# A change to a kernel

A Trainium2 kernel in raw Bass. Each change is traced through the code before it is run; then its result is given, and at the end why.

## The inputs

The reference program's inputs, by name, type and shape:

~~~text
x: float32 [64, 64, 128]
ctx_2048: float32 [64, 64, 256]
L0_xattn_w_qkv: float32 [384, 128]
L0_xattn_w_proj: float32 [128, 128]
L0_xattn_b_proj: float32 [128]
L0_ffn_router_w: float32 [8, 128]
L0_ffn_actor_w1: float32 [50, 128]
L0_ffn_actor_b1: float32 [50]
L0_ffn_actor_w2: float32 [6, 50]
L0_ffn_actor_b2: float32 [6]
L0_ffn_gate_w: float32 [8, 336, 128]
L0_ffn_up_w: float32 [8, 336, 128]
L0_ffn_down_w: float32 [8, 128, 336]
L1_xattn_Wq: float32 [128, 1024]
L1_xattn_Wkv: float32 [256, 2048]
L1_xattn_null_kv: float32 [2, 64]
L1_xattn_Wout: float32 [1024, 128]
L1_xattn_ln_scale: float32 [128]
L1_xattn_ln_bias: float32 [128]
L1_ffn_norm_weight: float32 [128]
L1_ffn_router_w: float32 [8, 128]
L1_ffn_sw1: float32 [128, 512]
L1_ffn_sb1: float32 [512]
L1_ffn_sw2: float32 [512, 128]
L1_ffn_sb2: float32 [128]
L1_ffn_ew1: float32 [8, 128, 512]
L1_ffn_eb1: float32 [8, 512]
L1_ffn_ew2: float32 [8, 512, 128]
L1_ffn_eb2: float32 [8, 128]
~~~

## The kernel

This version passes the check below. Parts that the changes do not touch are left out, as marked.

~~~python
from contextlib import ExitStack, contextmanager
from itertools import product
import numpy as np
import concourse.bass as bass
from concourse import mybir
F32 = mybir.dt.float32
F32R = mybir.dt.float32r
ALU = mybir.AluOpType
ACT = mybir.ActivationFunctionType
AX = mybir.AxisListType
P = 128
B, N, C = 64, 64, 128
UNITS = B * N // P
GROUP = 4
GROUPS = UNITS // GROUP
ROUTED = 5
COLS = GROUP * P
# ... lines 18 to 22 left out
BAND = FOUR * D0
# ... lines 24 to 27 left out
REST = HIDDEN0 - WHOLE * P
MIXED_AFTER = (0, 2, 4, 5, 7)
LN_EPS = 1e-5
ROW = C + 2
REGION = B * N
TILE = 512
TILES = 2 * B * N // TILE + E - 1
def chunk_plan():
    plan, mixed = [], []
    for m in range(len(MIXED_AFTER)):
        parts, at = [], m * P
        while at < (m + 1) * P:
            e, first = at // REST, at % REST
            count = min(REST - first, (m + 1) * P - at)
# ... lines 42 to 49 left out
class Earlier:
    def __init__(self):
        self.sems, self.held = [], ExitStack()
    def clear(self, eng, part=0, parts=1):
        for s in self.sems[part::parts]:
            eng.sem_clear(s)
    def replace(self, sems, held):
        self.held.close()
        self.sems, self.held = sems, held
@contextmanager
def stage(nc, earlier):
    with ExitStack() as ctx:
        taken, held = [], ExitStack()
        ctx.sem = lambda name: taken.append(held.enter_context(nc.semaphore(name))) or taken[-1]
# ... lines 64 to 67 left out
class Mark:
    def __init__(self, ctx, nc, name, per=1):
        self.sem, self.per = ctx.sem(name), per
    def credit(self, eng):
        eng.sem_inc(self.sem, 2 * self.per)
    def at(self, u, j=None):
        return u * self.per + (2 * self.per + (self.per if j is None else j))
class At:
    def __init__(self, k, j, lag, width):
        m = j - lag
        self.u, self.half = width * k + m, width // 2 * k + m // 2
        self.slot, self.slot4 = m % 2, m % 4
def pipeline(units, depth, step, width=2):
    for t in range(units + depth):
        step(lambda lag, t=t: At(t // width, t % width, lag, width), lambda lag, t=t: 0 <= t - lag < units)
def finish_stats(nc, ctx, tag, stats, mean, rstd, rms):
    var = ctx.enter_context(nc.sbuf_tensor(f"{tag}_var", [P, UNITS], F32))
    tmp = ctx.enter_context(nc.sbuf_tensor(f"{tag}_tmp", [P, 2, UNITS], F32))
    root = ctx.enter_context(nc.sbuf_tensor(f"{tag}_root", [P, UNITS], F32))
    chain = ctx.sem(f"{tag}_stat_steps")
    rooted = ctx.sem(f"{tag}_rooted")
    asked = ctx.sem(f"{tag}_root_asked")
    ready = ctx.sem(f"{tag}_stats_ready")
    def vector(dve):
        n = [0]
        def link(ins):
            n[0] += 1
            ins.then_inc(chain, 1)
            dve.wait_ge(chain, n[0])
        even_mean, even_m2 = stats[:, :, 1], stats[:, :, 2]
        odd_mean, odd_m2 = stats[:, :, 4], stats[:, :, 5]
        link(dve.tensor_tensor(mean[:, :], even_mean, odd_mean, ALU.add))
        link(dve.tensor_scalar(mean[:, :], mean[:, :], 0.5, None, ALU.mult))
        link(dve.tensor_tensor(tmp[:, 0, :], even_mean, odd_mean, ALU.subtract))
        link(dve.tensor_tensor(tmp[:, 0, :], tmp[:, 0, :], tmp[:, 0, :], ALU.mult))
        link(dve.tensor_tensor(tmp[:, 1, :], even_m2, odd_m2, ALU.add))
        link(dve.tensor_scalar(tmp[:, 1, :], tmp[:, 1, :], 1.0 / C, None, ALU.mult))
        link(dve.scalar_tensor_tensor(out=var[:, :], in0=tmp[:, 0, :], scalar=0.25, in1=tmp[:, 1, :],
                                      op0=ALU.mult, op1=ALU.add))
        if rms:
            link(dve.tensor_scalar(tmp[:, 0, :], var[:, :], LN_EPS, 1e-8, ALU.add, ALU.mult))
            dve.tensor_tensor(tmp[:, 0, :], tmp[:, 0, :], var[:, :], ALU.add).then_inc(asked, 1)
        else:
            dve.tensor_scalar(tmp[:, 0, :], var[:, :], LN_EPS, None, ALU.add).then_inc(asked, 1)
        dve.wait_ge(rooted, 1)
        dve.reciprocal(rstd[:, :], root[:, :]).then_inc(ready, 1)
    def scalar(act):
# ... lines 115 to 120 stand in the diff
    def __init__(self, nc, ctx, a):
        def split(name, shape):
            return [ctx.enter_context(nc.sbuf_tensor(f"b_{name}_{n}", shape, F32R)) for n in ("hi", "lo")]
        self.w_hi, self.w_lo = split("w", [P, 2, CHUNKS, P])
        self.wd_hi, self.wd_lo = split("wd", [P, CHUNKS, C])
        self.aw_hi, self.aw_lo = split("aw", [P, P])
        self.rw = ctx.enter_context(nc.sbuf_tensor("b_rw", [P, 2, E], F32R))
        flat = lambda t: t.rearrange("p s c -> p (s c)")
        wide = CHUNKS * P
        jobs = []
        for m in range(2):
            jobs += pieces(flat(self.w_hi[:, m, :, :]), flat(self.w_lo[:, m, :, :]), a["b_w"][m], wide // 3)
        jobs += pieces(flat(self.wd_hi[:, :, :]), flat(self.wd_lo[:, :, :]), a["b_wd"], wide // 3)
        jobs += pieces(self.rw[:, 0, :], self.rw[:, 1, :], a["b_rw"]) + pieces(self.aw_hi[:, :], self.aw_lo[:, :], a["b_aw1T"])
# ... lines 135 to 141 stand in the diff
        def ps(name, shape):
            return ctx.enter_context(nc.psum_tensor("a_" + name, shape, F32))
        def sem(name):
            return ctx.sem("a_" + name)
# ... lines 146 to 150 left out
        mean = sb("mean", [P, UNITS])
        rstd = sb("rstd", [P, UNITS])
        xn = sb("xn", [P, 2, C])
# ... lines 154 to 167 left out
        raw_w = sb("raw_w", [P, coming.SLOTS, coming.widest])
# ... lines 169 to 174 left out
        raw_ps = out_ps[:, 0, :, :]
        o_ps = out_ps[:, 1, :, :].rearrange("p g (t c) -> p (g t) c", t=4)
        loaded, first_stats, zeroed, y_begun = sem("loaded"), sem("first_stats"), sem("zeroed"), sem("y_begun")
# ... lines 178 to 183 stand in the diff
        v_in = [sem(f"v_in{s}") for s in range(2)]
        xn_done, biased = mark("xn_done"), mark("biased")
        xnT_ps_done, xnT_done = mark("xnT_ps_done"), mark("xnT_done")
# ... lines 187 to 193 left out
        vec_stats, act_stats, stats_ready = finish_stats(nc, ctx, "a", stats, mean, rstd, False)
        def head_values(t, r=slice(0, P)):
# ... lines 196 to 198 left out
        def raw_of(i):
            src = coming.jobs[i][2]
            return raw_w[0:src.shape[0], i % coming.SLOTS, 0:src.shape[1]]
        block = ctx.block()
        @block.sync
        def _(sp):
# ... lines 205 to 209 left out
            for dst, src in ((wqkv[:, :, :], w_qkvT), (wproj[:, :, :], w_projT), (bias_bc[:, :], b_proj),
                             (ident[:, :], consts["ident"]), (headmask[:, :], consts["headmask"])):
                sp.dma_start(dst, src).then_inc(loaded, 16)
            def step(at, on):
                if on(0):
                    a = at(0)
                    sp.wait_ge(scores_done.sem, scores_done.at(a.u - 2))
                    sp.dma_start(kT[:, a.slot, :, :].rearrange("p b k -> p (b k)")[:, N:3 * N],
                                 ctx_kT[:, bass.ds(a.u * P, P)]).then_inc(k_in[a.slot], 16)
                    sp.wait_ge(cv_done.sem, cv_done.at(a.u - 2))
                    sp.dma_start(cv[:, a.slot, :], ctx_v[:, bass.ds(a.u * P, P)]).then_inc(v_in[a.slot], 16)
# ... lines 221 to 223 left out
                    if not odd and 0 <= i < len(coming.jobs):
                        if i >= coming.SLOTS:
                            sp.wait_ge(w_lo_made, i - coming.SLOTS + 1)
                        sp.dma_start(raw_of(i), coming.jobs[i][2]).then_inc(w_landed[i % coming.SLOTS], 16)
            sp.wait_ge(blanked, 1)
            pipeline(UNITS, DEPTH, step, 4)
            sp.dma_start(rows[E * REGION:, :].rearrange("(p r) f -> p (r f)", p=P), blank[:, :]).then_inc(filled, 16)
            sp.wait_ge(filled, 16 * (UNITS + 1))
        @block.gpsimd
        def _(pool):
# ... lines 234 to 238 left out
            pool.wait_ge(loaded, 5 * 16)
            pool.wait_ge(zeroed, 1)
            def split(u):
                i, low = divmod(u - AFTER, 2)
                if 0 <= i < len(coming.jobs):
                    hi, lo, src = coming.jobs[i]
                    if low:
                        pool.wait_ge(w_hi_made, i + 1)
                        pool.tensor_tensor(lo, raw_of(i), hi.bitcast(F32), ALU.subtract).then_inc(w_lo_made, 1)
                    else:
                        pool.wait_ge(w_landed[i % coming.SLOTS], 16 * (i // coming.SLOTS + 1))
                        pool.tensor_tensor(hi, raw_of(i), zero[0:src.shape[0], 0:1].to_broadcast(list(src.shape)), ALU.subtract
                                           ).then_inc(w_hi_made, 1)
            def step(at, on):
# ... lines 253 to 259 left out
                pool.sem_inc(values_begun, 1)
# ... lines 261 to 264 left out
                pool.wait_ge(xn_done.sem, xn_done.at(u))
# ... lines 266 to 278 left out
        def _(act):
# ... lines 280 to 295 left out
            def queries(a):
                act.wait_ge(qkv_done.sem, qkv_done.at(a.u))
                act.wait_ge(qx_done.sem, qx_done.at(a.u - 2))
                act.activation(qT[:, a.slot, :], in_ps[:, 1, :], ACT.Copy,
                               scale=float(D0) ** -0.5).then_inc(qkv_out.sem, 1)
# ... lines 301 to 313 left out
            def step(at, on):
# ... lines 315 to 329 left out
                if on(0):
                    own_values(at(0))
# ... lines 332 to 343 stand in the diff
                      y_done):
                m.credit(pe)
            pe.wait_ge(loaded, 5 * 16)
            def scores(a):
# ... lines 348 to 351 left out
                for b, t, i in product(range(2), range(2), range(FOUR)):
                    rows = slice(i * BAND, (i + 1) * BAND)
                    m = pe.matmul(score_ps[:, i, b, t, :], qx[rows, a.slot, b, 2 * t:2 * t + 2, :].rearrange("p h q -> p (h q)"),
                                  kT[rows, a.slot, b, :], start=True, stop=True)
# ... lines 356 to 377 left out
            def turn_x(a, old):
                pe.wait_ge(xn_done.sem, xn_done.at(a.u))
                if old:
                    pe.wait_ge(resid_done.sem, resid_done.at(old.u))
                pe.transpose(in_ps[:, 0, :], xn[:, a.slot, :], ident[:, :]).then_inc(xnT_ps_done.sem, 1)
            def turn_outputs(a, new):
# ... lines 384 to 387 left out
                pe.transpose(y_ps, o[:, :, :, :].rearrange("p b r d -> p (b r d)"), ident[:, :]).then_inc(oT_ps_done.sem, 1)
# ... lines 389 to 396 left out
            def project_out(a, new):
# ... lines 398 to 400 left out
                pe.sem_inc(y_begun, 1)
# ... lines 402 to 431 left out
        def _(dve):
            for m in (xn_done, max_done, sub_done, recip_done, o_done, resid_done):
                m.credit(dve)
            for s in range(4):
                dve.wait_ge(x_loaded[s], 16)
                for u in range(s * UNITS // 4, (s + 1) * UNITS // 4):
                    m = dve.bn_stats(stats[:, u, :], x[:, u, :])
            m.then_inc(first_stats, 1)
            dve.wait_ge(first_stats, 1)
            vec_stats(dve)
            dve.wait_ge(stats_ready, 1)
            def shift(a, b):
# ... lines 444 to 447 left out
                dve.wait_ge(max_done.sem, max_done.at(a.u, b + 1))
                dve.wait_ge(probT_ps_done.sem, probT_ps_done.at(a.u - 1, b + 1))
                dve.tensor_tensor(prob[:, b, :, :].rearrange("p (i t) k -> p i t k", t=2), score_ps[:, :, b, :, :],
                                  by_band(top[:, b, :]).unsqueeze(3).to_broadcast([P, FOUR, 2, KEYS0]),
                                  ALU.subtract).then_inc(sub_done.sem, 1)
            def normalise(a, b):
                dve.wait_ge(turned.sem, turned.at(a.u, b + 1))
                if b == 0:
                    dve.wait_ge(oT_ps_done.sem, oT_ps_done.at(a.u - 1))
                dve.reciprocal(recip[:, b, :], o_ps[:, :, D0]).then_inc(recip_done.sem, 1)
# ... lines 458 to 461 left out
            def step(at, on):
                if on(0):
                    a = at(0)
                    dve.wait_ge(xnT_ps_done.sem, xnT_ps_done.at(a.u - 2))
                    dve.tensor_scalar(xn[:, a.slot, :], x[:, bass.ds(a.u, 1), :].rearrange("p a f -> p (a f)"),
                                      mean[:, bass.ds(a.u, 1)], rstd[:, bass.ds(a.u, 1)],
                                      ALU.subtract, ALU.mult).then_inc(xn_done.sem, 1)
                if on(1):
                    shift(at(1), 0)
                if on(2):
                    normalise(at(2), 0)
                if on(1):
# ... lines 474 to 479 stand in the diff
                    dve.wait_ge(y_done.sem, y_done.at(a.u))
                    dve.wait_ge(biased.sem, biased.at(a.u))
# ... lines 482 to 488 stand in the diff
    def __init__(self, ctx, name):
        self.sem = ctx.sem(name)
    def credit(self, eng):
        eng.sem_inc(self.sem, self.AHEAD)
    def at(self, n):
        return self.AHEAD + n
class Routing:
    def __init__(self, nc, ctx):
        def sb(name, shape, dt=F32):
            return ctx.enter_context(nc.sbuf_tensor("route_" + name, shape, dt))
        self.sums = sb("sums", [P, 2, P], F32R)
        self.before = sb("before", [P, E, E])
        self.first_row = sb("first_row", [P, E])
        self.ids = sb("ids", [P, 2, UNITS])
        self.in_group = sb("in_group", [P, E])
        self.seen = sb("seen", [P, E], F32R)
        self.dest = sb("dest", [P, 2, GROUP], mybir.dt.int32)
        self.pay = sb("pay", [P, 2, GROUP, ROW])
class SplitWeights:
    def __init__(self, nc, ctx, tag, jobs, nth, raw=None, slots=3):
        self.jobs, self.slots, self.nth = jobs, slots, nth
        widest = max(src.shape[1] for _, _, src in jobs)
        self.raw = (ctx.enter_context(nc.sbuf_tensor(f"{tag}_raw", [P, self.slots, widest], F32)) if raw is None
                    else raw[:, 0:self.slots * widest].rearrange("p (s n) -> p s n", n=widest))
        self.landed = [ctx.sem(f"{tag}_w_landed{s}") for s in range(self.slots)]
        self.hi_made = ctx.sem(f"{tag}_w_hi")
        self.pool_split, self.dve_split = ctx.sem(f"{tag}_w_pool"), ctx.sem(f"{tag}_w_dve")
    def source(self, i):
        rows, n = self.jobs[i][2].shape
# ... lines 518 to 528 left out
    def scalar(self, act, first, last):
        for i in range(first, last):
            act.wait_ge(self.landed[i % self.slots], 16 * (i // self.slots + 1))
            act.activation(self.jobs[i][0], self.source(i), ACT.Copy).then_inc(self.hi_made, 1)
    def rest(self, eng, first, last, is_pool):
        for i in range(first, last):
            if (i % self.nth == self.nth - 1) == is_pool:
                hi, lo, _ = self.jobs[i]
                eng.wait_ge(self.hi_made, i + 1)
                eng.tensor_tensor(lo, self.source(i), hi.bitcast(F32), ALU.subtract
                                  ).then_inc(self.pool_split if is_pool else self.dve_split, 1)
    def share(self, s, steps):
        n = len(self.jobs)
        return n * s // steps, n * (s + 1) // steps
def pieces(hi, lo, src, most=1024):
# ... lines 544 to 550 stand in the diff
    MATS = 2
    ZG, ZU = 3, 2
    LAG = 4
# ... lines 554 to 557 left out
    TOTAL = GROUPS * S
# ... lines 559 to 573 left out
    with stage(nc, earlier) as ctx:
        def sb(name, shape, dt=F32):
            return ctx.enter_context(nc.sbuf_tensor(tag + name, shape, dt))
        def ps(name, shape):
            return ctx.enter_context(nc.psum_tensor(tag + name, shape, F32))
        def sem(name):
            return ctx.sem(tag + name)
        def tally(name):
# ... lines 582 to 589 stand in the diff
        h_hi, h_lo = (sb(f"h_{n}", [P, HS, COLS], F32R) for n in ("hi", "lo"))
        gw, gm = sb("gw", [P, WS, COLS]), sb("gm", [P, len(mixed_tiles), COLS])
        yT = sb("yT", [P, 2, COLS])
# ... lines 593 to 600 left out
        aw_hi, aw_lo = held.aw_hi, held.aw_lo
# ... lines 602 to 606 left out
        small = ((ab1[:, :], a["b_ab1"]), (aw2[:, :], a["b_aw2T"]), (ab2[:, :], a["b_ab2"]),
                 (kcode[:, :], a["kcode"]), (before[:, :, :], a["before"]))
        zg_ps, zu_ps = ps("zg", [P, ZG, COLS]), ps("zu", [P, ZU, COLS])
# ... lines 610 to 616 stand in the diff
        exp_done, scored, scT_ps_done, scT_done = (tally(n) for n in ("exp", "scored", "scT_ps", "scT"))
        r_step = sem("r_step")
        gate_done, up_done, sg_done, weighed = (tally(n) for n in ("gate", "up", "sg", "weighed"))
        h_done, hi_done, lo_done, down_done = (tally(n) for n in ("h", "hi", "lo", "down"))
        copied, fin_ps_done, resid_done = tally("copied"), tally("fin_ps"), tally("resid")
        stored = sem("stored")
        c_landed = [sem(f"c_landed{s}") for s in range(2)]
# ... lines 624 to 630 stand in the diff
            g, rest = divmod(n - offset, S)
            return g if rest == 0 and 0 <= g < GROUPS else None
        def unit_tiles(g):
# ... lines 634 to 640 left out
        def _(sp):
            for dst, src in small:
                sp.dma_start(dst, src).then_inc(loaded, 16)
            def from_dram(dst, g, e):
                return sp.dma_start(dst, gates[g:g + 1, e, :].to_broadcast([dst.shape[0], COLS]))
            for g in range(GROUPS):
                sp.wait_ge(scT_done.sem, scT_done.at(g + 1))
                sp.dma_start(gates[g, :, :], scT[:, g % 2, :]).then_inc(stored, 16)
                sp.wait_ge(stored, 16 * (g + 1))
                for i in range(len(gate_tiles)):
# ... lines 651 to 658 left out
                    else:
# ... lines 660 to 663 left out
                        for e, _, count in PLAN[s]:
                            from_dram(gm[row:row + count, n, :], g, e).then_inc(gm_in[n], 16)
                            row += count
                for i in range(2 * g, 2 * g + 2):
                    if i < len(coming.jobs):
                        if i >= 2:
                            sp.wait_ge(c_lo_made, 2 * (i - 1))
                        sp.dma_start(coming.raw[:, i % 2, :], coming.jobs[i][2]).then_inc(c_landed[i % 2], 16)
# ... lines 672 to 674 left out
        def _(pool):
# ... lines 676 to 678 left out
            def split(n):
# ... lines 680 to 682 left out
                if 0 <= piece < len(coming.jobs) and rest < 20 and not odd and q < 4:
# ... lines 684 to 686 left out
                    src = coming.raw[:, piece % 2, cols]
                    if low:
                        pool.wait_ge(c_hi_made, 2 * piece + half + 1)
                        pool.tensor_tensor(lo[:, cols], src, hi[:, cols].bitcast(F32), ALU.subtract).then_inc(c_lo_made, 1)
                    else:
                        pool.wait_ge(c_landed[piece % 2], 16 * (piece // 2 + 1))
                        pool.tensor_tensor(hi[:, cols], src, zero[:, 0:1].to_broadcast([P, coming.PIECE]), ALU.subtract
                                           ).then_inc(c_hi_made, 1)
            for n in ticks:
                split(n)
                m = n - 1
                if 0 <= m < TOTAL:
                    pool.wait_ge(hi_done.sem, hi_done.at(m + 1))
                    pool.wait_ge(down_done.sem, down_done.at(m + 1 - HS))
                    pool.tensor_tensor(h_lo[:, m % HS, :], h[:, m % HF, :], h_hi[:, m % HS, :].bitcast(F32), ALU.subtract
                                       ).then_inc(lo_done.sem, 1)
        @block.scalar
# ... lines 704 to 710 stand in the diff
                    act.wait_ge(down_done.sem, down_done.at((g + 1) * S))
                    act.wait_ge(fin_ps_done.sem, fin_ps_done.at(g - 1))
# ... lines 713 to 717 left out
                if 0 <= m < TOTAL:
                    act.wait_ge(h_done.sem, h_done.at(m + 1))
# ... lines 720 to 727 stand in the diff
                        last = act.activation(xn[:, i, :], x[:, u, :], ACT.Identity, scale=rstd[:, u:u + 1],
                                              bias=shift[:, u:u + 1])
                    last.then_inc(xn_done.sem, 1)
                g = due(n, hook["xT"])
                if g is not None:
# ... lines 733 to 736 left out
                if g is not None:
                    act.wait_ge(soft_done.sem, soft_done.at(g + 1))
                    act.activation(probs[:, :, :], probs[:, :, :], ACT.Exp).then_inc(exp_done.sem, 1)
                    act.wait_ge(loaded, 16 * len(small))
                    act.wait_ge(hidden_done.sem, hidden_done.at(g + 1))
                    act.wait_ge(logits_done.sem, logits_done.at(g))
                    act.activation(ah[:, :], t_ps[0:AH, :], ACT.Gelu_apprx_tanh, bias=ab1[:, 0:1]).then_inc(gelu_done.sem, 1)
                g = due(n, hook["scT"])
                if g is not None:
# ... lines 746 to 751 stand in the diff
                      fin_ps_done):
                m.credit(pe)
# ... lines 754 to 774 left out
            for n in ticks:
                g = due(n, hook["xT"])
                if g is not None:
                    pe.wait_ge(xn_done.sem, xn_done.at(g + 1))
# ... lines 779 to 797 left out
                if g is not None:
                    pe.wait_ge(copied.sem, copied.at(g + 1))
                    pe.wait_ge(gelu_done.sem, gelu_done.at(min(g + 3, GROUPS)))
                    pe.wait_ge(scT_done.sem, scT_done.at(min(g + 2, GROUPS)))
# ... lines 802 to 806 left out
                if g is not None:
                    pe.wait_ge(loaded, 16 * len(small))
# ... lines 809 to 815 left out
                if g is not None:
# ... lines 817 to 819 left out
                    for i in range(GROUP):
                        m = pe.transpose(t_ps[0:E, i * P:(i + 1) * P], score[:, i, :], ident[:, :])
# ... lines 822 to 825 left out
                    down(n - LAG)
        @block.vector
# ... lines 828 to 837 stand in the diff
                ins.then_inc(r_step, 1)
                dve.wait_ge(r_step, count[0])
# ... lines 840 to 842 left out
            first = before[:, :, :].unsqueeze(1).to_broadcast([P, GROUP, E, E])
            wide_k = lambda t: t.unsqueeze(2).to_broadcast([P, GROUP, KMAX])
            over = lambda t: t.unsqueeze(1).to_broadcast([P, GROUP, KMAX])
            def softmax(g):
# ... lines 847 to 853 left out
                dve.tensor_tensor(probs[:, :, :], probs[:, :, :], wide(red[:, :]), ALU.subtract).then_inc(soft_done.sem, 1)
            def ranks(g, n):
# ... lines 856 to 860 left out
                if n == 1:
                    if g == 0:
                        dve.wait_ge(loaded, 16 * len(small))
# ... lines 864 to 904 left out
            for n in ticks:
# ... lines 906 to 909 left out
                if g is not None:
                    dve.wait_ge(xhi_done.sem, xhi_done.at(g + 1))
                    dve.wait_ge(up_done.sem, up_done.at((g - 1) * S if g else 0))
                    dve.tensor_tensor(x_lo[:, g % 2, :], t_ps[:, :], x_hi[:, g % 2, :].bitcast(F32),
                                      ALU.subtract).then_inc(xlo_done.sem, 1)
                g = due(n, hook["soft"])
                if g is not None:
                    softmax(g)
                g = due(n, FINISH)
                if g is not None:
# ... lines 920 to 922 left out
                for k, offset in enumerate(hook["ranks"]):
                    g = due(n, offset)
                    if g is not None:
                        ranks(g, k)
                for k, offset in enumerate(hook["choose"]):
# ... lines 928 to 968 stand in the diff
        def split(name, shape):
            return [ctx.enter_context(nc.sbuf_tensor(f"c_{name}_{n}", shape, F32R)) for n in ("hi", "lo")]
        self.wq_hi, self.wq_lo = split("wq", [P, PAIRS, P])
        self.wk_hi, self.wk_lo = split("wk", [P, 2, PAIRS, P])
        self.wv_hi, self.wv_lo = split("wv", [P, 2, H * D1])
        flat = lambda t: t.rearrange("p r c -> p (r c)")
        self.jobs = pieces(flat(self.wq_hi[:, :, :]), flat(self.wq_lo[:, :, :]), a["c_wq"], 2 * self.PIECE)
        for cc in range(2):
            self.jobs += pieces(flat(self.wk_hi[:, cc, :, :]), flat(self.wk_lo[:, cc, :, :]), a["c_wk"][cc], 2 * self.PIECE)
        for cc in range(2):
            self.jobs += pieces(self.wv_hi[:, cc, :], self.wv_lo[:, cc, :], a["c_wv"][cc], 2 * self.PIECE)
        self.raw = raw[:, 0:4 * self.PIECE].rearrange("p (s n) -> p s n", s=2)
def attention1(nc, earlier, x, stats, ident, a, route, dest_rows, held, norms):
    with stage(nc, earlier) as ctx:
        def sb(name, shape, dt=F32):
            return ctx.enter_context(nc.sbuf_tensor("c_" + name, shape, dt))
        def ps(name, shape):
            return ctx.enter_context(nc.psum_tensor("c_" + name, shape, F32))
        def sem(name):
            return ctx.sem("c_" + name)
        def tally(name):
            return Tally(ctx, "c_" + name)
        def split(name, shape):
# ... lines 992 to 1003 left out
        mean, rstd, shift = sb("mean", [P, UNITS]), sb("rstd", [P, UNITS]), sb("shift", [P, UNITS])
        xn = sb("xn", [P, 4, C])
# ... lines 1006 to 1044 left out
        loaded, zeroed, shifted, negated = sem("loaded"), sem("zeroed"), sem("shifted"), sem("negated")
# ... lines 1046 to 1060 left out
        vec_stats, act_stats, stats_ready = finish_stats(nc, ctx, "c_s", stats, mean, rstd, False)
# ... lines 1062 to 1095 left out
        def _(sp):
# ... lines 1097 to 1101 left out
            for dst, src in small:
                sp.dma_start(dst, src).then_inc(loaded, 16)
# ... lines 1104 to 1113 left out
        def _(pool):
# ... lines 1115 to 1118 left out
            def split_context(w):
                if is_unit(w):
# ... lines 1121 to 1124 left out
                    pool.tensor_tensor(c_hi[:, p % 2, :, cols], craw[:, p % 2, :, cols],
                                       zero[:, 0:1].unsqueeze(2).to_broadcast([P, CC, P]), ALU.subtract).then_inc(hi_c.sem, 1)
                    pool.wait_ge(hi_c.sem, hi_c.at(w + 1))
                    pool.tensor_tensor(c_lo[:, p % 2, :, cols], craw[:, p % 2, :, cols],
                                       c_hi[:, p % 2, :, cols].bitcast(F32), ALU.subtract).then_inc(lo_c.sem, 1)
            def scale(w, i):
# ... lines 1131 to 1136 left out
            def scale_y(w):
                if is_unit(w) and w % GROUP == GROUP - 1 and w < UNITS - 1:
# ... lines 1139 to 1141 left out
                    pool.wait_ge(loaded, 16 * len(small))
# ... lines 1143 to 1151 left out
            def compare(g):
# ... lines 1153 to 1156 left out
                pool.tensor_tensor(ge[:, :, :, :], by_j, by_e, ALU.subtract).then_inc(compared.sem, 1)
# ... lines 1158 to 1164 left out
            def route_on_pool(n):
                if n == 0:
# ... lines 1167 to 1169 left out
                    pool.tensor_tensor(route.sums[:, :, :].rearrange("p n f -> p (n f)"), sums_raw,
                                       zero[:, 0:1].to_broadcast([P, 2 * P]), ALU.subtract).then_inc(rw_made, 1)
# ... lines 1172 to 1194 left out
        def _(act):
# ... lines 1196 to 1199 left out
            def normalise(w):
                if is_unit(w):
                    act.wait_ge(shifted, 1)
                    act.wait_ge(turned_x.sem, turned_x.at(w - 3))
                    act.activation(xn[:, w % 4, :], x[:, w, :], ACT.Identity, scale=rstd[:, w:w + 1],
                                   bias=shift[:, w:w + 1]).then_inc(normed.sem, 1)
# ... lines 1206 to 1211 left out
            def queries_out(u, i):
                if is_qk(u):
# ... lines 1214 to 1216 left out
                    act.activation(qx[:, p % 2, r:r + 2, :].rearrange("p r t -> p (r t)"), p_ps[:, i, :], ACT.Copy,
                                   scale=float(D1) ** -0.5).then_inc(q_out.sem, 1)
            def keys_out(u, i):
                if is_qk(u):
# ... lines 1221 to 1224 left out
                    act.activation(kx[:, p % 2, r:r + 2, :].rearrange("p r t -> p (r t)"), p_ps[:, i, :], ACT.Identity,
                                   bias=less_nk[:, 0:1]).then_inc(k_out.sem, 1)
            def null_prob(w):
                if is_unit(w):
                    act.wait_ge(clipped.sem, clipped.at(w + 1))
                    act.wait_ge(added.sem, added.at(w - 1))
                    act.activation(p0[:, w % 2, :, :], top[:, w % 2, :, :], ACT.Exp, scale=-1.0).then_inc(p0_done.sem, 1)
# ... lines 1232 to 1248 left out
            def out_turned(w):
# ... lines 1250 to 1252 left out
                if is_unit(w) and w % 2 == 0:
# ... lines 1254 to 1256 left out
                    act.activation(yT[:, :], yT_ps, ACT.Identity, bias=y_null[:, 0:1]).then_inc(y_out.sem, 1)
            def roots(w):
                if is_unit(w) and w % GROUP == GROUP - 1:
                    g = w // GROUP
                    act.wait_ge(var_done.sem, var_done.at(g + 1))
                    act.activation(y_root[:, :], y_var[:, :], ACT.Sqrt).then_inc(root_done.sem, 1)
                    if 1 <= g <= ROUTED:
                        act.wait_ge(r_var_done.sem, r_var_done.at(g))
                        act.wait_ge(r_scaled.sem, r_scaled.at(g - 1))
                        act.activation(r_root[:, :], r_var[:, :], ACT.Sqrt).then_inc(r_root_done.sem, 1)
# ... lines 1267 to 1270 left out
            def fill(g):
# ... lines 1272 to 1274 left out
                for u in range(GROUP):
                    for i in range(2):
                        m = act.activation(pay[:, i, u, 2:], x[:, g * GROUP + u, :], ACT.Identity, scale=r_rstd[:, g % 2, u:u + 1],
                                           bias=r_shift[:, g % 2, u:u + 1])
# ... lines 1279 to 1305 left out
        def _(pe):
# ... lines 1307 to 1352 left out
            def scores(w):
                if is_unit(w):
# ... lines 1355 to 1358 left out
                    for r in range(PAIRS):
                        for b in range(2):
                            for par in range(2):
                                rows, at = head_rows[par], w % 2 * P + b * N
# ... lines 1363 to 1444 left out
        def _(dve):
# ... lines 1446 to 1477 left out
            def subtract(w):
# ... lines 1479 to 1506 left out
            count = [0]
            def link(ins):
                count[0] += 1
                ins.then_inc(y_step, 1)
                dve.wait_ge(y_step, count[0])
# ... lines 1512 to 1561 left out
            chain = [0]
# ... lines 1563 to 1597 left out
            def choose(g):
                ahead = ge[:, :, :, :].rearrange("p u e j -> p u (e j)")
                beats = gt[:, :, :, :].rearrange("p u e j -> p u (e j)")
                first = route.before[:, :, :].rearrange("p e j -> p (e j)").unsqueeze(1).to_broadcast([P, GROUP, E * E])
# ... lines 1602 to 1685 left out
def sorted_experts(nc, earlier, x, stats, ident, a, rows, planes, out, route, norms):
    tag = "d_"
    CH = 4
# ... lines 1689 to 1697 left out
    PAY, XN = 3, 3
    W = 2 * CH * P
    with stage(nc, earlier) as ctx:
        def sb(name, shape, dt=F32):
            return ctx.enter_context(nc.sbuf_tensor(tag + name, shape, dt))
        def ps(name, shape):
            return ctx.enter_context(nc.psum_tensor(tag + name, shape, F32))
        def sem(name):
            return ctx.sem(tag + name)
# ... lines 1707 to 1714 left out
        sums, before, first_row, ids, in_group, seen = (route.sums, route.before, route.first_row, route.ids, route.in_group,
                                                        route.seen)
# ... lines 1717 to 1719 left out
        mean, rstd = norms.mean, norms.rstd
        xn = sb("xn", [P, XN, GROUP, C])
# ... lines 1722 to 1763 left out
        loaded, norm_in = sem("loaded"), sem("norm_in")
        xn_done, xT_done, xhi_done, xlo_done = (tally(n) for n in ("xn", "xT", "xhi", "xlo"))
# ... lines 1766 to 1786 left out
        last_part = slice(norms.FIRST_PART, UNITS)
# ... lines 1788 to 1818 left out
        def bias(k, c):
# ... lines 1820 to 1940 left out
        def _(act):
# ... lines 1942 to 1957 left out
            def hidden(s):
                k, c = divmod(s, CH)
                if s < CH * JOBS and not on_dve(k, c):
                    act.wait_ge(z_done.sem, z_done.at(s + 1))
                    act.wait_ge(lo_done.sem, lo_done.at(s + 1 - HF))
                    act.activation(h[:, s % HF, :], z_ps[:, s % ZS, :], ACT.Relu,
                                   bias=bias(k, c)).then_inc(h_act.sem, 1)
# ... lines 1965 to 1996 left out
            def step(k, c):
                weights.scalar(act, *share(k, c))
                if c == 0:
# ... lines 2000 to 2002 left out
                    act.activation(y_sb[:, j % 2, :], y_ps[:, j % 2, :], ACT.Identity,
                                   bias=bias(j, CH)).then_inc(y_done.sem, 1)
# ... lines 2005 to 2010 left out
        def _(pe):
# ... lines 2012 to 2066 left out
            def turn_shared(i):
                pe.wait_ge(xn_done.sem, xn_done.at(i + 1))
                pe.wait_ge(xlo_done.sem, xlo_done.at(job_of(i)))
                turn(t_ps, lambda u: xn[:, i % XN, u, :]).then_inc(xT_done.sem, 1)
# ... lines 2071 to 2119 left out
        def _(dve):
# ... lines 2121 to 2124 left out
            def link(ins, chain):
                steps[chain] += 1
                ins.then_inc(chain, 1)
                dve.wait_ge(chain, steps[chain])
            def normalise(g):
# ... lines 2130 to 2136 left out
                m.then_inc(xn_done.sem, 1)
# ... lines 2138 to 2149 left out
            def choose(g, c):
# ... lines 2151 to 2153 left out
                first = before[:, :, :].unsqueeze(1).to_broadcast([P, GROUP, E, E])
# ... lines 2155 to 2212 left out
            def low(s):
# ... lines 2214 to 2220 left out
                if 0 <= q < CH * JOBS:
                    dve.wait_ge(hi_done.sem, hi_done.at(q + 1))
                    dve.wait_ge(down_done.sem, down_done.at(q + 1 - HS))
                    dve.tensor_tensor(h_lo[:, q % HS, :], h[:, q % HF, :], h_hi[:, q % HS, :].bitcast(F32),
                                      ALU.subtract).then_inc(lo_done.sem, 1)
            def drain():
# ... lines 2227 to 2232 left out
                dve.wait_ge(loaded, 16 * len(small))
# ... lines 2234 to 2311 left out
            for i in range(BY_POOL + len(SUMS_AT), GROUPS):
                join(i)
def program(nc, a, rows, gates, planes, out):
    with ExitStack() as ctx:
        earlier = Earlier()
        x = ctx.enter_context(nc.sbuf_tensor("x_resid", [P, UNITS, C], F32))
        stats = ctx.enter_context(nc.sbuf_tensor("x_stats", [P, UNITS, 6], F32))
        ident = ctx.enter_context(nc.sbuf_tensor("identity", [P, P], F32))
        headmask = ctx.enter_context(nc.sbuf_tensor("headmask", [P, FOUR], F32))
        route = Routing(nc, ctx)
        norms = Norms(nc, ctx)
        with ExitStack() as last_two:
# ... lines 2324 to 2332 stand in the diff
            @block.sync
            def _(sp):
                earlier.clear(sp, 0, 5)
            @block.scalar
            def _(act):
                earlier.clear(act, 1, 5)
            @block.vector
            def _(dve):
                earlier.clear(dve, 2, 5)
            @block.gpsimd
            def _(pool):
                earlier.clear(pool, 3, 5)
            @block.tensor
            def _(pe):
                earlier.clear(pe, 4, 5)
        earlier.replace([], ExitStack())
# ... lines 2349 to 2405 left out
def kernel(**inputs):
# ... lines 2407 to 2412 left out
    rows = nc.dram_tensor("rows_dram", (E * REGION + TILE, ROW), F32, kind="Internal").ap()
    gates = nc.dram_tensor("gates_dram", (GROUPS, E, COLS), F32, kind="Internal").ap()
# ... lines 2415 to 2419 left out
~~~

## The check

Each version is built for the chip and then run in the instruction-level simulator with its race detector on. The run must end, and the outputs must be finite and agree with the reference within bounds. A version can fail by a data race, a semaphore race, a deadlock, NaN or inf, wrong values, a read of memory that it has not written, or a refusal by the build. The simulator fills memory that was never written with NaN and refuses most reads of bytes that still belong to an earlier tile.

## Change 1, to the kernel above

~~~diff
--- before.py
+++ after.py
@@ -115,6 +115,47 @@
         act.wait_ge(asked, 1)
         act.activation(root[:, :], tmp[:, 0, :], ACT.Sqrt).then_inc(rooted, 1)
     return vector, scalar, ready
+class Norms:
+    FIRST_PART = UNITS - GROUP
+    def __init__(self, nc, ctx, name="norms_", rms=True):
+        def sb(part, shape):
+            return ctx.enter_context(nc.sbuf_tensor(name + part, shape, F32))
+        self.rms = rms
+        self.mean, self.rstd, self.var, self.root = (sb(n, [P, UNITS]) for n in ("mean", "rstd", "var", "root"))
+        if not rms:
+            self.shift, self.xn = sb("shift", [P, UNITS]), sb("xn", [P, GROUP, C])
+        self.tmp = sb("tmp", [P, 2, UNITS])
+    def vector(self, dve, stats, part, chain, count, asked, rooted, ready):
+        def link(ins):
+            count[0] += 1
+            ins.then_inc(chain, 1)
+            dve.wait_ge(chain, count[0])
+        mean, rstd, var, root = (t[:, part] for t in (self.mean, self.rstd, self.var, self.root))
+        first, second = self.tmp[:, 0, part], self.tmp[:, 1, part]
+        even_mean, even_m2 = stats[:, part, 1], stats[:, part, 2]
+        odd_mean, odd_m2 = stats[:, part, 4], stats[:, part, 5]
+        link(dve.tensor_tensor(mean, even_mean, odd_mean, ALU.add))
+        link(dve.tensor_scalar(mean, mean, 0.5, None, ALU.mult))
+        link(dve.tensor_tensor(first, even_mean, odd_mean, ALU.subtract))
+        link(dve.tensor_tensor(first, first, first, ALU.mult))
+        link(dve.tensor_tensor(second, even_m2, odd_m2, ALU.add))
+        link(dve.tensor_scalar(second, second, 1.0 / C, None, ALU.mult))
+        link(dve.scalar_tensor_tensor(out=var, in0=first, scalar=0.25, in1=second, op0=ALU.mult, op1=ALU.add))
+        if self.rms:
+            link(dve.tensor_scalar(first, var, LN_EPS, 1e-8, ALU.add, ALU.mult))
+            dve.tensor_tensor(first, first, var, ALU.add).then_inc(asked, 1)
+        else:
+            dve.tensor_scalar(first, var, LN_EPS, None, ALU.add).then_inc(asked, 1)
+        dve.wait_ge(rooted, 1)
+        if self.rms:
+            dve.reciprocal(rstd, root).then_inc(ready, 1)
+        else:
+            link(dve.reciprocal(rstd, root))
+            dve.scalar_tensor_tensor(out=self.shift[:, part], in0=mean, scalar=-1.0, in1=rstd, op0=ALU.mult, op1=ALU.mult
+                                     ).then_inc(ready, 1)
+    def scalar(self, act, part, asked, rooted):
+        act.wait_ge(asked, 1)
+        act.activation(self.root[:, part], self.tmp[:, 0, part], ACT.Sqrt).then_inc(rooted, 1)
 class ExpertWeights:
     PIECE = CHUNKS * P * 3 // 8
     SLOTS = 4
@@ -135,7 +176,7 @@
         self.jobs = jobs
         self.widest = wide // 3
 def attention0(nc, earlier, x, stats, ident, headmask, x_in, w_qkvT, w_projT, b_proj, ctx_kT, ctx_v, consts,
-               rows, coming):
+               rows, coming, lead):
     with stage(nc, earlier) as ctx:
         def sb(name, shape, dt=F32):
             return ctx.enter_context(nc.sbuf_tensor("a_" + name, shape, dt))
@@ -178,6 +219,9 @@
         values_begun = sem("values_begun")
         w_landed = [sem(f"w_landed{s}") for s in range(coming.SLOTS)]
         w_hi_made, w_lo_made = sem("w_hi_made"), sem("w_lo_made")
+        stats_taken = sem("stats_taken")
+        lead_steps, lead_asked, lead_rooted, lead_ready = (sem(n) for n in ("lead_steps", "lead_asked", "lead_rooted",
+                                                                             "lead_ready"))
         blanked, filled = sem("blanked"), sem("filled")
         x_loaded = [sem(f"x_loaded{s}") for s in range(4)]
         k_in = [sem(f"k_in{s}") for s in range(2)]
@@ -332,12 +376,18 @@
                     queries(at(0))
                 if on(2):
                     copy_raw(at(2), 1)
+                    if at(2).u == UNITS - 1:
+                        lead.scalar(act, slice(0, lead.FIRST_PART), lead_asked, lead_rooted)
                 if on(0):
                     own_keys(at(0))
                 if on(1):
                     exps(at(1), 1)
                     copy_probs(at(1), 0)
             pipeline(UNITS, DEPTH, step, 4)
+            act.wait_ge(lead_ready, 1)
+            for i in range(GROUP):
+                act.activation(lead.xn[:, i, :], x[:, i, :], ACT.Identity, scale=lead.rstd[:, i:i + 1],
+                               bias=lead.shift[:, i:i + 1])
         @block.tensor
         def _(pe):
             for m in (xnT_ps_done, qkv_done, scores_done, probT_ps_done, pv_done, turned, oT_ps_done,
@@ -474,6 +524,9 @@
                     shift(at(1), 1)
                 if on(2):
                     normalise(at(2), 1)
+                    if at(2).u == UNITS - 2:
+                        dve.wait_ge(stats_taken, UNITS - GROUP)
+                        lead.vector(dve, stats, slice(0, lead.FIRST_PART), lead_steps, [0], lead_asked, lead_rooted, lead_ready)
                 if on(3):
                     a = at(3)
                     xu = x[:, bass.ds(a.u, 1), :].rearrange("p a f -> p (a f)")
@@ -482,7 +535,7 @@
                     dve.tensor_tensor(xu, y_ps, xu, ALU.add).then_inc(resid_done.sem, 1)
                     dve.wait_ge(resid_done.sem, resid_done.at(a.u))
                     dve.bn_stats(stats[:, bass.ds(a.u, 1), :].rearrange("p a s -> p (a s)"),
-                                 x[:, bass.ds(a.u, 1), :].rearrange("p a f -> p (a f)"))
+                                 x[:, bass.ds(a.u, 1), :].rearrange("p a f -> p (a f)")).then_inc(stats_taken, 1)
             pipeline(UNITS, DEPTH, step, 4)
 class Tally:
     AHEAD = 8
@@ -544,7 +597,7 @@
     n = src.shape[1]
     return [(hi[:, i:min(i + most, n)], lo[:, i:min(i + most, n)], src[:, i:min(i + most, n)])
             for i in range(0, n, most)]
-def experts(nc, earlier, x, stats, ident, a, gates, held, coming):
+def experts(nc, earlier, x, stats, ident, a, gates, held, coming, lead):
     tag = "b_"
     S = CHUNKS
     PLAN = chunk_plan()
@@ -582,8 +635,7 @@
             return Tally(ctx, tag + name)
         w_hi, w_lo, wd_hi, wd_lo, rw = held.w_hi, held.w_lo, held.wd_hi, held.wd_lo, held.rw
         before = sb("before", [P, E, E])
-        mean, rstd, shift = sb("mean", [P, UNITS]), sb("rstd", [P, UNITS]), sb("shift", [P, UNITS])
-        xn = sb("xn", [P, GROUP, C])
+        rstd, shift, xn = lead.rstd, lead.shift, lead.xn
         x_hi, x_lo = (sb(f"x_{n}", [P, 2, COLS], F32R) for n in ("hi", "lo"))
         uw = sb("uw", [P, 2, COLS])
         h = sb("h", [P, HF, COLS])
@@ -610,7 +662,7 @@
         y_ps = ps("y", [P, COLS])
         t_ps, l_ps = ps("t", [P, COLS]), ps("l", [P, COLS])
         logit_ps = l_ps[:, 0:GROUP * 2 * E].rearrange("p (u n e) -> p u n e", n=2, e=E)
-        loaded, shifted = sem("loaded"), sem("shifted")
+        loaded = sem("loaded")
         xn_done, xT_ps_done, xhi_done, xlo_done = (tally(n) for n in ("xn", "xT_ps", "xhi", "xlo"))
         router_done, summed, max_done, soft_done = (tally(n) for n in ("router", "summed", "max", "soft"))
         hidden_done, gelu_done, logits_done, al_done = (tally(n) for n in ("hidden", "gelu", "logits", "al"))
@@ -624,7 +676,9 @@
         c_hi_made, c_lo_made = sem("c_hi_made"), sem("c_lo_made")
         gw_in = [sem(f"gw_in{i}") for i in range(WS)]
         gm_in = [sem(f"gm_in{i}") for i in range(len(mixed_tiles))]
-        vec_stats, act_stats, stats_ready = finish_stats(nc, ctx, tag + "s", stats, mean, rstd, False)
+        lead_steps, lead_asked, lead_rooted, lead_ready = (sem(n) for n in ("lead_steps", "lead_asked", "lead_rooted",
+                                                                             "lead_ready"))
+        last_part = slice(lead.FIRST_PART, UNITS)
         block = ctx.block()
         ticks = range(-START, TOTAL + FINISH - S + 5)
         def due(n, offset):
@@ -704,7 +758,6 @@
         def _(act):
             for m in (xn_done, xhi_done, gelu_done, exp_done, scT_done, sg_done, hi_done, copied):
                 m.credit(act)
-            act_stats(act)
             for n in ticks:
                 g = due(n, READ)
                 if g is not None:
@@ -720,8 +773,11 @@
                     act.wait_ge(down_done.sem, down_done.at(m + 1 - HS))
                     act.activation(h_hi[:, m % HS, :], h[:, m % HF, :], ACT.Copy).then_inc(hi_done.sem, 1)
                 g = due(n, hook["norm"])
-                if g is not None:
-                    act.wait_ge(shifted, 1)
+                if g == 0:
+                    act.sem_inc(xn_done.sem, 1)
+                elif g is not None:
+                    if g == GROUPS - 1:
+                        act.wait_ge(lead_ready, 1)
                     act.wait_ge(xT_ps_done.sem, xT_ps_done.at(g))
                     for i in range(GROUP):
                         u = g * GROUP + i
@@ -746,6 +802,8 @@
                     act.wait_ge(scT_ps_done.sem, scT_ps_done.at(g + 1))
                     act.wait_ge(weighed.sem, weighed.at((g - 1) * S if g else 0))
                     act.activation(scT[:, g % 2, :], t_ps[0:E, :], ACT.Copy).then_inc(scT_done.sem, 1)
+                    if g == 0:
+                        lead.scalar(act, last_part, lead_asked, lead_rooted)
         @block.tensor
         def _(pe):
             for m in (xT_ps_done, router_done, hidden_done, logits_done, scT_ps_done, gate_done, up_done, down_done,
@@ -828,10 +886,6 @@
         def _(dve):
             for m in (xlo_done, summed, soft_done, max_done, al_done, scored, h_done, weighed, resid_done):
                 m.credit(dve)
-            vec_stats(dve)
-            dve.wait_ge(stats_ready, 1)
-            dve.scalar_tensor_tensor(out=shift[:, :], in0=mean[:, :], scalar=-1.0, in1=rstd[:, :], op0=ALU.mult,
-                                     op1=ALU.mult).then_inc(shifted, 1)
             count = [0]
             def link(ins):
                 count[0] += 1
@@ -928,41 +982,13 @@
                     g = due(n, offset)
                     if g is not None:
                         choose(g, k)
+                        if g == 0 and k == 2:
+                            lead.vector(dve, stats, last_part, lead_steps, [0], lead_asked, lead_rooted, lead_ready)
                 g = due(n, FINISH + 4)
                 if g is not None:
                     dve.wait_ge(resid_done.sem, resid_done.at(g + 1))
                     for i in range(GROUP):
                         dve.bn_stats(stats[:, g * GROUP + i, :], x[:, g * GROUP + i, :])
-class Norms:
-    FIRST_PART = UNITS - GROUP
-    def __init__(self, nc, ctx):
-        def sb(name, shape):
-            return ctx.enter_context(nc.sbuf_tensor("norms_" + name, shape, F32))
-        self.mean, self.rstd, self.var, self.root = (sb(n, [P, UNITS]) for n in ("mean", "rstd", "var", "root"))
-        self.tmp = sb("tmp", [P, 2, UNITS])
-    def vector(self, dve, stats, part, chain, count, asked, rooted, ready):
-        def link(ins):
-            count[0] += 1
-            ins.then_inc(chain, 1)
-            dve.wait_ge(chain, count[0])
-        mean, rstd, var, root = (t[:, part] for t in (self.mean, self.rstd, self.var, self.root))
-        first, second = self.tmp[:, 0, part], self.tmp[:, 1, part]
-        even_mean, even_m2 = stats[:, part, 1], stats[:, part, 2]
-        odd_mean, odd_m2 = stats[:, part, 4], stats[:, part, 5]
-        link(dve.tensor_tensor(mean, even_mean, odd_mean, ALU.add))
-        link(dve.tensor_scalar(mean, mean, 0.5, None, ALU.mult))
-        link(dve.tensor_tensor(first, even_mean, odd_mean, ALU.subtract))
-        link(dve.tensor_tensor(first, first, first, ALU.mult))
-        link(dve.tensor_tensor(second, even_m2, odd_m2, ALU.add))
-        link(dve.tensor_scalar(second, second, 1.0 / C, None, ALU.mult))
-        link(dve.scalar_tensor_tensor(out=var, in0=first, scalar=0.25, in1=second, op0=ALU.mult, op1=ALU.add))
-        link(dve.tensor_scalar(first, var, LN_EPS, 1e-8, ALU.add, ALU.mult))
-        dve.tensor_tensor(first, first, var, ALU.add).then_inc(asked, 1)
-        dve.wait_ge(rooted, 1)
-        dve.reciprocal(rstd, root).then_inc(ready, 1)
-    def scalar(self, act, part, asked, rooted):
-        act.wait_ge(asked, 1)
-        act.activation(self.root[:, part], self.tmp[:, 0, part], ACT.Sqrt).then_inc(rooted, 1)
 class ProjectionWeights:
     PIECE = 256
     def __init__(self, nc, ctx, a, raw):
@@ -2324,9 +2350,10 @@
             projections = ProjectionWeights(nc, last_two, a, route.pay[:, :, :, :].rearrange("p n u f -> p (n u f)"))
             with ExitStack() as first_two:
                 units = ExpertWeights(nc, first_two, a)
+                lead = Norms(nc, first_two, "lead_", False)
                 attention0(nc, earlier, x, stats, ident, headmask, a["x"], a["a_wqkvT"], a["a_wprojT"], a["a_bproj"],
-                           a["a_ctx_kT"], a["a_ctx_v"], a, rows, units)
-                experts(nc, earlier, x, stats, ident, a, gates, units, projections)
+                           a["a_ctx_kT"], a["a_ctx_v"], a, rows, units, lead)
+                experts(nc, earlier, x, stats, ident, a, gates, units, projections, lead)
             attention1(nc, earlier, x, stats, ident, a, route, rows, projections, norms)
         sorted_experts(nc, earlier, x, stats, ident, a, rows, planes, out, route, norms)
         with nc.Block() as block:
~~~

### Trace

1. Hunks in order.
   - `Norms` moves up and gains `name` and `rms`. With `rms=False` it adds `shift`, `xn` and a shift computation.
   - `attention0` takes `lead` and gets the semaphores `stats_taken`, `lead_steps`, `lead_asked`, `lead_rooted`, `lead_ready`.
   - Scalar, attention0: `lead.scalar` after `copy_raw(at(2), 1)` for unit `UNITS - 1`. After the pipeline it waits `lead_ready` and does four activations into `lead.xn`.
   - Vector, attention0: `lead.vector` after `normalise(at(2), 1)` for unit `UNITS - 2`. `bn_stats` now increments `stats_taken`.
   - `experts`: own statistics, `shifted`, `mean` and `xn` are removed. `rstd, shift, xn` come from `lead`. The norm hook for g = 0 becomes a `sem_inc`, and g = 7 waits `lead_ready`. `lead.scalar` and `lead.vector` run on columns 28..31.
   - `program`: `lead` is made in `first_two`.

2. Sizes. UNITS = 64*64/128 = 32, GROUP = 4, GROUPS = 8, FIRST_PART = 28. `lead` costs five [P,32] tensors (640 B), `tmp` 256 B and `xn` 2048 B, so 2944 B per partition. `experts` gives back about as much; attention0 gains it. The total cannot be formed from the printed lines, and the growth is small.

3. Lag arithmetic in `pipeline`: `u = width*k + m` with `m = t%4 - lag`, so at(lag).u = t - lag. Vector reaches `at(2).u == 30` at t = 32. Scalar reaches `at(2).u == 31` at t = 33. The two sides of the handshake sit one step apart.

4. Is `stats_taken >= 28` reachable at t = 32? The increments come from `on(3)`: unit u at t = u + 3. Before `on(3)` of t = 32, units 0..28 are issued, which is 29 increments. The wait is met once unit 27's `bn_stats` has completed. The Trainium skill makes VectorE a strict FIFO, so the 28th increment means columns 0..27 are written. Unit 28's column is not read. That wait closes, and all the increments come from one engine.

5. Inside `lead.vector`: seven links on `lead_steps`, then `tensor_scalar(first, var, LN_EPS, ...)` increments `lead_asked`, then `dve.wait_ge(rooted, 1)`. Only Scalar's Sqrt increments `rooted`, at Scalar's step 33 after `copy_raw` of unit 31. So Vector stands still at t = 32 before its `on(3)` block. Among what it has not yet issued: `dve.tensor_tensor(xu, y_ps, xu, ALU.add).then_inc(resid_done.sem, 1)` for unit 29, and everything from t = 33 on.

6. Does Scalar need anything from there before its Sqrt? At t = 32, `exps(at(1), 1)` of unit 31 needs `sub_done` of unit 31. `shift(at(1), 0)` and `shift(at(1), 1)` at t = 32 stand ahead of `lead.vector`, so that is supplied.

7. Next, the outputs path. `pe.transpose(y_ps, o...)` writes the turned outputs into `y_ps`, and the residual later reads the projection from `y_ps`. Neither use has a slot index, so `y_ps` is one buffer. The transpose of unit 30 may therefore start only after Vector has read unit 29's projection, that is after `resid_done` of unit 29. The waits in `turn_outputs` are left out. Printed `turn_x` does wait `resid_done.at(old.u)`, but it runs only while `on(0)`, up to t = 31. A correct version needs the same order for unit 30 by some wait.

8. When is unit 30 turned? `normalise(a, 0)` waits `oT_ps_done.at(a.u - 1)`. At t = 33 it handles unit 31 and needs unit 30 turned. `o` has no slot either. Unit 30's `o` is made by `normalise` at t = 32, ahead of `lead.vector`. So the turn of unit 30 belongs to about step 33, with lag 3, matching Vector's `on(3)` residual.

9. Who takes the turned outputs out of PSUM? GpSimd and DMA cannot reach PSUM, by the Trainium skill's page on PSUM. Vector's credited marks are `xn_done, max_done, sub_done, recip_done, o_done, resid_done`, none of them for a copy of oT. That leaves Scalar. Scalar's step after `own_values` is visible: `queries`, `copy_raw(at(2), 1)`, `own_keys`, `exps`, `copy_probs`. None of these copies oT, so that copy is in the omitted earlier lines of the step, ahead of `copy_raw(at(2), 1)` and hence ahead of `lead.scalar`.

10. Run t = 33 with the copy at lag 3. Scalar waits for `oT_ps_done` of unit 30. TensorE's transpose of unit 30 waits for `resid_done` of unit 29. Vector's residual of unit 29 stands behind `dve.wait_ge(rooted, 1)`. `rooted` comes from Scalar after that copy. This is a closed cycle. The copy's exact lag is in omitted lines. A lag of 4 on Scalar would ask for unit 29 and escape this path. But TensorE's turn of unit 30 could still stand ahead of the products that `copy_raw` of unit 31 needs.

11. Would issuing `lead.vector` at t = 33 have mattered? There `on(3)` of t = 32 would be past, which shows that the one-step offset is what makes the exposure.

12. After the pipeline: `act.wait_ge(lead_ready, 1)` follows `rstd` and `shift`, because the reciprocal is linked before `shift`. x[:, 0:4] is final, since `stats_taken` covers those units. `lead.xn` has no semaphore, but experts is a later stage; the end of a block is the boundary for it, as for the trailing `bn_stats`.

13. experts: `act.sem_inc(xn_done.sem, 1)` replaces group 0's increment, so `xn_done.at(1)` is met and the later counts agree. Groups 1..6 read columns 4..27, made in attention0. Group 7 reads 28..31 after `lead_ready`. The removed `shifted` wait is replaced by these.

14. `lead.vector` on columns 28..31 sits after `choose(0, 2)` and waits for Scalar's Sqrt after the scT copy of g = 0. That copy needs `scored` from `choose`. If k = 2 is the last part, `scored` is issued before; the list `hook["choose"]` is left out. The stats columns 28..31 are rewritten only at g = 7's finish, far later.

15. Weighing. Counts, columns and values agree, and no unwritten read appears. The heaviest item is the Vector wait for `rooted` at t = 32, ahead of the residual of unit 29, while Scalar's Sqrt lies after its step-33 work on the outputs. With one `y_ps` and the oT copy at lag 3, the cycle is closed on every schedule. The lag and the PE order rest on omitted lines, so some doubt stays. The forecast is a deadlock in attention0 near the pipeline's end.

Verdict before the run: it deadlocks (chance of passing: 33 in 100).

### Result

The version deadlocked.

~~~text
DeadlockException: Deadlock detected!
simulate(): machine quiescent with 9 timeline(s) still parked — deadlock:
  Core 0: PE waits for DVE, DVE waits for ACT, ACT waits for PE.
  Core 0: PE is stuck at I-4929 (Matmult, kernel.py:438): a_resid (Sem148) is 31 and must be >= 32. DVE I-5840 (TensorTensor, kernel.py:535) would add 1, but comes 3 instructions after I-5835, where DVE is stuck; 2 more instructions would add to it.
  Core 0: DVE is stuck at I-5835 (Reciprocal, kernel.py:153): a_lead_rooted (Sem114) is 0 and must be >= 1. ACT I-1708 (Activation, kernel.py:158) would add 1, but comes 10 instructions after I-1695, where ACT is stuck.
  Core 0: ACT is stuck at I-1695 (EventSemaphore, just before kernel.py:368): a_oT_ps (Sem145) is 32 and must be >= 33. PE I-4929 (Matmult, kernel.py:438) would add 1, but PE is stuck at it; 1 more instruction would add to it.
  Core 0: SP is stuck at I-5874 (EventSemaphore, just before kernel.py:697): barrier_Pool_Activation_PE_DVE_SP_release (Sem97) is 0 and must be >= 1. PL I-5877 (EventSemaphore, just before kernel.py:731) would add 4, but comes 1 instruction after I-5876, where PL is stuck; 4 more instructions would add to it.
  Core 0: PL is stuck at I-5876 (EventSemaphore, just after kernel.py:316): barrier_Pool_Activation_PE_DVE_SP_gather (Se
~~~

## Trying a fix

Steps 5, 7 and 10 found it. `a_lead_rooted` is 0 at `dve.wait_ge(rooted, 1)`, while `a_resid` 31 with 32 required is the missing residual of unit 29. `a_oT_ps` 33 is the turn of unit 30, which Scalar awaits ahead of its Sqrt. `lead.vector` must follow unit 29's residual.

~~~diff
--- before.py
+++ after.py
@@ -525,5 +525,5 @@
                 if on(2):
                     normalise(at(2), 1)
-                    if at(2).u == UNITS - 2:
+                    if at(2).u == UNITS - 1:
                         dve.wait_ge(stats_taken, UNITS - GROUP)
                         lead.vector(dve, stats, slice(0, lead.FIRST_PART), lead_steps, [0], lead_asked, lead_rooted, lead_ready)
~~~

Vector now enters `lead.vector` at t = 33, with the residual of unit 29 already issued. TensorE can turn unit 30 and Scalar can reach its Sqrt in the same step; the turn of unit 31 likely belongs to step 34. The wait for 28 `stats_taken` increments stays reachable. No space is added. The risk is the handshake in `experts`, where left-out hooks decide whether Scalar reaches the second Sqrt while Vector waits. Chance of passing: 77 in 100.

The patched version passed the check.

The pass confirms that the cycle is gone and that the unchanged handshake in `experts` completes; the patched version was not run on a chip. The patch cures the fault. It gives up the one-step head start of Vector's statistics chain over Scalar's Sqrt.

"`lead.vector` must follow unit 29's residual" is too wide: with the Sqrt where it stands, only its `dve.wait_ge(rooted, 1)` must. The forecast's step for turning unit 31 rested on left-out lines.

## Why change 1 failed

A wait on an in-order engine must not stand ahead of work that the producer needs before it can make the increment, directly or through a third engine. The rule comes from the code and the message.

Before the change, `vec_stats(dve)` and `act_stats(act)` stood ahead of the tick loops in `experts`, so no pipeline work lay between the two sides.

The Trainium skill's page on debugging hangs lists an unsatisfiable set of semaphore waits as a cause of hangs, so a chip would hang as well (not run).

The trace in hindsight. The forecast was right. Step 10 decided it, and its three waits are the ones in the message.

Step 7's residual wait in `turn_outputs` and step 9's copy placed ahead of `copy_raw(at(2), 1)` rested on left-out lines. The message now confirms both, and the lag-4 escape that step 10 allowed is gone. Step 11's t = 33 is where the patched version issues `lead.vector`. Step 14's `hook["choose"]` order stays unprinted, though the patched version keeps that call unchanged and passes.

To carry over. When a two-engine handshake is inserted into a software pipeline, compare the step at which each side waits and increments, and list the work that stands behind the wait on the one engine and ahead of the increment on the other.
